# A change to a kernel

A Trainium2 kernel in Tile for eight cores. Each change is traced through the code before it is run; then its result is given, and at the end why.

## The inputs

From the reference program:

~~~python
kernel_name = 'mk_conv_preact_d2_conv_nchw64_ce596e'
_drawn_inputs = setup_float32
def setup_float32(seed: int = 0):
    np.random.seed(seed)
    _w = jnp.asarray
    def _rec_inputs():
        import jax
        import jax.numpy as jnp
        _gk = jax.random.key(0)
        x = 1.508e-05 + 1 * jax.random.normal(jax.random.fold_in(_gk, 1), (16, 64, 256, 256), jnp.float32)
        return x
    x = _rec_inputs()
    def _L0_conv_setup():
        import jax, jax.numpy as jnp
        import numpy as np
        from jax import lax
        EPS = 1e-08
        def _depthwise_sobel(x):
            c = x.shape[1]
            kx = jnp.array([[-1.0, 0.0, 1.0], [-2.0, 0.0, 2.0], [-1.0, 0.0, 1.0]], dtype=x.dtype)
            ky = jnp.array([[1.0, 2.0, 1.0], [0.0, 0.0, 0.0], [-1.0, -2.0, -1.0]], dtype=x.dtype)
            wx = jnp.tile(kx[None, None], (c, 1, 1, 1))
            wy = jnp.tile(ky[None, None], (c, 1, 1, 1))
            dn = lax.conv_dimension_numbers(x.shape, wx.shape, ('NCHW', 'OIHW', 'NCHW'))
            gx = lax.conv_general_dilated(x, wx, window_strides=(1, 1), padding='SAME', dimension_numbers=dn, feature_group_count=c)
            gy = lax.conv_general_dilated(x, wy, window_strides=(1, 1), padding='SAME', dimension_numbers=dn, feature_group_count=c)
            return jnp.sqrt(gx * gx + gy * gy + EPS)
        key = jax.random.key(0)
        x = jax.random.normal(key, (16, 64, 256, 256), dtype=jnp.float32)
        return {'x': x}
    _L0_conv_all = _L0_conv_setup()
    _L0_conv_in = {k: v for k, v in _L0_conv_all.items() if k in ()}
    del _L0_conv_all
    def _L1_conv_setup():
        import jax, jax.numpy as jnp
        import numpy as np
        NC = 64
        B, H, W = (32, 128, 128)
        key = jax.random.key(0)
        kx, = jax.random.split(key, 1)
        x = jax.random.normal(kx, (B, NC, H, W), dtype=jnp.float32)
        exp_param = jnp.eye(NC, dtype=jnp.float32)[:, :, None, None]
        bias = jnp.zeros((NC, 1, 1), dtype=jnp.float32)
        return {'x': x, 'exp_param': exp_param, 'bias': bias}
    _L1_conv_all = _L1_conv_setup()
    _L1_conv_in = {k: v for k, v in _L1_conv_all.items() if k in ('exp_param', 'bias', )}
    del _L1_conv_all
    return {
        "x": x,
        "L1_conv_exp_param": _L1_conv_in["exp_param"],
        "L1_conv_bias": _L1_conv_in["bias"],
    }
def setup_float32(seed=0):
    import zlib
    import numpy as np
    out = dict(_drawn_inputs(seed))
    spreads = {'L1_conv_bias': (0.0, 0.419)}
    factors = {}
    for name, (base, spread) in spreads.items():
        noise = np.random.default_rng([zlib.crc32(name.encode()), seed]).standard_normal(out[name].shape)
        drawn = base * np.exp(spread * noise) if base else spread * noise
        out[name] = jnp.asarray(drawn.astype(out[name].dtype))
    for name, factor in factors.items():
        out[name] = (out[name] * factor).astype(out[name].dtype)
    return out
def setup_inputs():
    return {k: jnp.asarray(v).astype(jnp.bfloat16) for k, v in setup_float32(0).items()}
~~~

## The kernel

This version passes the check below.

~~~python
import contextlib
import math
import numpy as np
import concourse.bass as bass
import concourse.tile as tile
from concourse import mybir
from concourse.libnrt import get_dma_mask_from_physical, logical_to_physical_core_id
BF = mybir.dt.bfloat16
F32 = mybir.dt.float32
AF = mybir.ActivationFunctionType
ALU = mybir.AluOpType
NB = 16
C = 64
W = 256
RPC = 32
HR = 16
WP = W + 2
NPX = HR * W
CH = 2048
NCH = NPX // CH
ND = 3
NG = 4
NX = 4
DEPTH = 3
GROUPS = [list(range(8))]
def input_shard_spec():
    return {}
def _tables():
    ident = np.eye(128, dtype=np.float32)
    ch = np.arange(128) % C
    grp = (ch[:, None] // 2 == ch[None, :] // 2).astype(np.float32) / 32.0
    flags = np.ones((8, 128, 2), dtype=np.float32)
    flags[0, :64, 0] = 0.0
    flags[7, 64:, 1] = 0.0
    return ident, grp, flags
def _credit_signals():
    table = [()] * 128
    for base in range(0, 128, 8):
        zero = logical_to_physical_core_id(base, 0)
        to = []
        for q in range(1, 8):
            one = logical_to_physical_core_id(base + q, 0)
            mask = get_dma_mask_from_physical(zero, one)
            engines = [e for e in range(16) if mask >> e & 1]
            to.append((one, engines[q % len(engines)]))
        table[zero] = tuple(to)
    return tuple(table)
def kernel(tc: tile.TileContext, ins: dict, outs: list) -> None:
    nc = tc.nc
    x = ins["x"]
    out = outs[0]
    ident_np, grp_np, flags_np = _tables()
    signals = _credit_signals()
    ident_d = nc.inline_tensor(ident_np, name="ident_tab")
    grp_d = nc.inline_tensor(grp_np, name="grp_tab")
    flags_d = nc.inline_tensor(flags_np, name="flags_tab")
    pid = nc.sync.partition_id()
    row0 = nc.sync.snap(pid * RPC)
    rtop = nc.sync.snap((pid * RPC + 255) % 256)
    rbot = nc.sync.snap((pid * RPC + RPC) % 256)
    with contextlib.ExitStack() as es:
        cp = es.enter_context(tc.sbuf_pool(name="const", bufs=1))
        wp = es.enter_context(tc.sbuf_pool(name="wp", bufs=3))
        yp = es.enter_context(tc.sbuf_pool(name="yp", bufs=2))
        x1p = es.enter_context(tc.sbuf_pool(name="x1p", bufs=4))
        sp = es.enter_context(tc.sbuf_pool(name="small", bufs=3))
        lp = es.enter_context(tc.sbuf_pool(name="land", bufs=1))
        pp = es.enter_context(tc.psum_pool(name="pp", bufs=3))
        ps = es.enter_context(tc.psum_pool(name="ps", bufs=2))
        xbs = [lp.tile([128, HR + 2, WP], BF, name="xt%d" % k) for k in range(NX)]
        stage = lp.tile([128, HR + 2, WP], BF, name="stage")
        lands = [lp.tile([128, 7, CH], BF, name="land%d" % k) for k in range(ND)]
        gaths = [lp.tile([128, 8, 4], F32, name="gath%d" % k) for k in range(NG)]
        shared = [t[:] for t in (*lands, *gaths, *xbs)]
        nsems = NB + 2 + 2 * NB * NCH - ND + 2 * NX
        cc = es.enter_context(tc.collective(replica_groups=GROUPS, shared_outs=shared, sems=nsems))
        es.enter_context(tc.manual_schedule())
        xsems, xcreds = cc.sems[:NX], cc.sems[NX : 2 * NX]
        sems = iter(cc.sems[2 * NX :])
        xts = {}
        def load(i):
            xt = xbs[i % NX]
            nc.sync.dma_start(out=xt[0:64, 1:18, 1:257], in_=x[i, :, bass.ds(row0, 17), :])
            nc.sync.dma_start(out=xt[64:128, 0:17, 1:257], in_=x[i, :, bass.ds(row0 + 15, 17), :])
            nc.sync.dma_start(out=xt[0:64, 0:1, 1:257], in_=x[i, :, bass.ds(rtop, 1), :])
            nc.sync.dma_start(out=xt[64:128, 17:18, 1:257], in_=x[i, :, bass.ds(rbot, 1), :])
            xts[i] = xt
        def load_static(dst, i, r):
            lo, hi = RPC * r, RPC * r + RPC
            a = 1 if r == 0 else 0
            nc.sync.dma_start(out=dst[0:64, a:18, 1:257], in_=x[i, :, lo - 1 + a : lo + 17, :])
            b = 17 if r == 7 else 18
            nc.sync.dma_start(out=dst[64:128, 0:b, 1:257], in_=x[i, :, lo + 15 : lo + 15 + b, :])
        def load_late(i):
            xt = xbs[i % NX]
            xsem, xcred = xsems[i % NX], xcreds[i % NX]
            for arm in tc.SwitchCoreId([mybir.EngineType.Pool, mybir.EngineType.SP], n=128):
                r = arm.logical % 8
                base = arm.logical - r
                one = logical_to_physical_core_id(base + 1, arm.node_id_4)
                zero = logical_to_physical_core_id(base, arm.node_id_4)
                if r == 0:
                    cc.remote_sem_update(
                        xcred, pid=one % 8, routing_id=arm.pa.rid,
                        dma_engine_mask=get_dma_mask_from_physical(arm.pa.phys, one), release=[xt[:]],
                    )
                    inc = bin(get_dma_mask_from_physical(one, zero)).count("1")
                    cc.wait_inc(xsem, inc, acquire=[xt[:]])
                    continue
                load_static(xt, i, r)
                if r == 1:
                    load_static(stage, i, 0)
                    inc = bin(get_dma_mask_from_physical(zero, one)).count("1")
                    cc.wait_inc(xcred, inc, block_collective=True)
                    cc.remote_dma(
                        xt[:], stage[:], remote_sem=xsem, pid=zero % 8, routing_id=arm.pa.rid,
                        dma_engine_mask=get_dma_mask_from_physical(arm.pa.phys, zero),
                    )
                else:
                    cc.wait_entry_barrier(synchronizes=[xt[:]])
            xts[i] = xt
        idf = cp.tile([128, 128], F32, name="idf")
        grp = cp.tile([128, 128], F32, name="grp")
        fl = cp.tile([128, 2], F32, name="fl")
        ebd = cp.tile([128, 128], BF, name="ebd")
        bias_b = cp.tile([128, 1], BF, name="bias_b")
        bias = cp.tile([128, 1], F32, name="bias")
        nfl = cp.tile([128, 2], F32, name="nfl")
        zer = cp.tile([128, HR + 2, 2], BF, name="zer")
        eps8 = cp.tile([128, 1], F32, name="eps8")
        eps5 = cp.tile([128, 1], F32, name="eps5")
        lnt = cp.tile([128, 1], F32, name="lnt")
        warm = cp.tile([128, 512], BF, name="warm")
        wt = {v: cp.tile([128, 128], BF, name="w%d" % int(v + 2)) for v in (1.0, 2.0, -1.0, -2.0)}
        dts = [cp.tile([128, HR, WP], BF, name="d%d" % k) for k in range(2)]
        nc.scalar.dma_start(out=idf[:], in_=ident_d[:, :])
        load(0)
        nc.scalar.dma_start(out=grp[:], in_=grp_d[:, :])
        nc.sync.dma_start(out=fl[:], in_=flags_d[bass.ds(pid, 1), :, :].rearrange("a p f -> (a p) f"))
        nc.vector.memset(ebd[:], 0.0)
        e2 = ins["L1_conv_exp_param"].rearrange("i j a b -> i (j a b)")
        bi = ins["L1_conv_bias"].rearrange("c a b -> c (a b)")
        for h in range(2):
            nc.scalar.dma_start(out=bias_b[h * 64 : h * 64 + 64, :], in_=bi)
            nc.scalar.dma_start(out=ebd[h * 64 : h * 64 + 64, h * 64 : h * 64 + 64], in_=e2)
        nc.vector.memset(zer[:], 0.0)
        nc.vector.memset(stage[:, 0, :], 0.0)
        nc.vector.memset(stage[:, :, 0:258:257], 0.0)
        nc.vector.memset(eps8[:], 1e-8)
        nc.vector.memset(eps5[:], 1e-5)
        nc.vector.memset(lnt[:], math.log(0.1))
        for k in range(2):
            nc.vector.memset(dts[k][:, :, 0:258:257], 0.0)
        for v in wt:
            nc.vector.tensor_scalar(out=wt[v][:], in0=idf[:], scalar1=v, scalar2=None, op0=ALU.mult)
        nc.vector.tensor_scalar(out=nfl[:], in0=fl[:], scalar1=-1.0, scalar2=1.0, op0=ALU.mult, op1=ALU.add)
        nc.vector.tensor_copy(out=bias[:], in_=bias_b[:])
        nex = [0]
        def exchange(st):
            gath = gaths[nex[0] % NG]
            nex[0] += 1
            sem = next(sems)
            inc = cc.remote_dma_broadcast_einops(gath[:], st[:], remote_sem=sem, repeat="R p f -> S p R f")
            cc.wait_inc(sem, inc, acquire=[gath[:]])
            return gath
        def totals(gath, k):
            tot = ps.tile([128, 8, 2], F32, name="sm", tag="sm")
            nc.tensor.matmul(tot[:], grp[:], gath[:, :, k : k + 2], start=True, stop=True)
            return tot
        def moments(tot, sc):
            nc.vector.tensor_reduce(
                out=sc[:, 0:2], in_=tot[:].rearrange("p r f -> p f r"), axis=mybir.AxisListType.X, op=ALU.add
            )
            nc.vector.scalar_tensor_tensor(
                out=sc[:, 2:3], in0=sc[:, 0:1], scalar=sc[:, 0:1], in1=sc[:, 1:2], op0=ALU.mult, op1=ALU.subtract
            )
        def pack(bn, st, k):
            nc.vector.bn_aggr(out=st[:, k : k + 2], in_=bn[:])
            nc.vector.scalar_tensor_tensor(
                out=st[:, k + 1 : k + 2], in0=st[:, k : k + 1], scalar=st[:, k : k + 1], in1=st[:, k + 1 : k + 2],
                op0=ALU.mult, op1=ALU.add,
            )
        ps_of, sqs, bn1s, bn2s, g1, g2, scs, x1s, sc2s, exs, lss, t1s, t2s = {}, {}, {}, {}, {}, {}, {}, {}, {}, {}, {}, {}, {}
        def stats1(i, k):
            if k == 0:
                bn1s[i] = sp.tile([128, 8, 6], F32, name="bn1")
            nc.vector.bn_stats(out=bn1s[i][:, k, :], in_=xts[i][:, 1 + 2 * k : 3 + 2 * k, 1:257])
        def d_main(i, eng, r0=1, r1=15):
            xt, d = xts[i], dts[i % 2]
            eng.tensor_tensor(out=d[:, r0:r1, 1:257], in0=xt[:, r0:r1, 1:257], in1=xt[:, r0 + 2 : r1 + 2, 1:257], op=ALU.subtract)
        def tot1(i):
            t1s[i] = totals(g1.pop(i), 2)
        def head1(i):
            xt, d = xts[i], dts[i % 2]
            sc = sp.tile([128, 8], F32, name="sc1")
            moments(t1s.pop(i), sc)
            nc.vector.tensor_scalar(out=sc[:, 5:7], in0=nfl[:], scalar1=sc[:, 0:1], scalar2=None, op0=ALU.mult)
            nc.vector.tensor_scalar(out=xt[:, :, 0:258:257], in0=zer[:], scalar1=sc[:, 0:1], scalar2=None, op0=ALU.add)
            nc.vector.tensor_scalar(out=xt[:, 0, 1:257], in0=xt[:, 0, 1:257], scalar1=fl[:, 0:1], scalar2=sc[:, 5:6], op0=ALU.mult, op1=ALU.add)
            nc.vector.tensor_scalar(out=xt[:, 17, 1:257], in0=xt[:, 17, 1:257], scalar1=fl[:, 1:2], scalar2=sc[:, 6:7], op0=ALU.mult, op1=ALU.add)
            nc.vector.tensor_tensor(out=d[:, 0:16:15, 1:257], in0=xt[:, 0:16:15, 1:257], in1=xt[:, 2:18:15, 1:257], op=ALU.subtract)
            nc.vector.tensor_scalar(out=sc[:, 3:4], in0=sc[:, 2:3], scalar1=-1.0, scalar2=1e-5, op0=ALU.mult, op1=ALU.add)
            nc.vector.reciprocal(out=sc[:, 4:5], in_=sc[:, 3:4])
            scs[i] = sc
        def conv(i, k):
            xt, d = xts[i], dts[i % 2]
            p = pp.tile([128, 1024], F32, name="p", tag="p")
            r = 2 * k
            gx, gy = p[:, 0:512], p[:, 512:1024]
            taps = [
                (gx, 1.0, xt[:, r : r + 2, 2:258], True, False),
                (gx, 1.0, xt[:, r + 2 : r + 4, 2:258], False, False),
                (gy, 1.0, d[:, r : r + 2, 0:256], True, False),
                (gy, 1.0, d[:, r : r + 2, 2:258], False, False),
                (gy, 2.0, d[:, r : r + 2, 1:257], False, True),
                (gx, 2.0, xt[:, r + 1 : r + 3, 2:258], False, False),
                (gx, -1.0, xt[:, r : r + 2, 0:256], False, False),
                (gx, -1.0, xt[:, r + 2 : r + 4, 0:256], False, False),
                (gx, -2.0, xt[:, r + 1 : r + 3, 0:256], False, True),
            ]
            for o, w, src, st, sp_ in taps:
                nc.tensor.matmul(o, wt[w][:], src, start=st, stop=sp_)
            ps_of[i, k] = p
        def square(i, k):
            sq = wp.tile([128, 1024], BF, name="sq")
            nc.scalar.activation(out=sq[:], in_=ps_of.pop((i, k))[:], func=AF.Square)
            sqs[i, k] = sq
        def add(i, k):
            sq = sqs.pop((i, k))
            if k == 0:
                x1s[i] = x1p.tile([128, NPX], BF, name="x1")
                bn2s[i] = sp.tile([128, 8, 6], F32, name="bn2")
            nc.vector.tensor_tensor(out=x1s[i][:, k * 512 : k * 512 + 512], in0=sq[:, 0:512], in1=sq[:, 512:1024], op=ALU.add)
        def mag_ln(i, q):
            ls = wp.tile([128, 1024], F32, name="ls", bufs=2)
            s = x1s[i][:, q * 1024 : q * 1024 + 1024]
            nc.scalar.activation(out=ls[:], in_=s, func=AF.Ln, scale=scs[i][:, 4:5], bias=eps8[:])
            lss[i, q] = ls
        def mag_exp(i, q):
            nc.scalar.activation(out=x1s[i][:, q * 1024 : q * 1024 + 1024], in_=lss.pop((i, q))[:], func=AF.Exp, scale=0.5)
        def x1_pair(i, q):
            s = x1s[i][:, q * 1024 : q * 1024 + 1024]
            s3 = s.rearrange("p (r w) -> p r w", w=W)
            nc.vector.tensor_tensor(out=s3, in0=s3, in1=xts[i][:, 1 + 4 * q : 5 + 4 * q, 1:257], op=ALU.add)
        def stats2(i, k):
            nc.vector.bn_stats(out=bn2s[i][:, k, :], in_=x1s[i][:, k * 512 : k * 512 + 512])
        def front_end(i):
            st = sp.tile([128, 4], F32, name="st")
            if not (0 <= i < NB - 2):
                nc.vector.memset(st[:], 0.0)
            if i >= 0:
                pack(bn2s.pop(i), st, 0)
            if i + 2 < NB:
                pack(bn1s.pop(i + 2), st, 2)
            g2[i] = g1[i + 2] = exchange(st)
        def tot2(i):
            t2s[i] = totals(g2.pop(i), 0)
        def back_moments(i):
            sc2s[i] = sp.tile([128, 8], F32, name="sc2")
            moments(t2s.pop(i), sc2s[i])
        def back_scales(i):
            sc = sc2s[i]
            nc.scalar.activation(out=sc[:, 4:5], in_=sc[:, 2:3], func=AF.Ln, scale=-1.0, bias=eps5[:])
            nc.scalar.activation(out=sc[:, 7:8], in_=sc[:, 4:5], func=AF.Exp, scale=0.5, bias=lnt[:])
            nc.scalar.activation(out=sc[:, 6:7], in_=sc[:, 4:5], func=AF.Exp, scale=-0.5)
        def back_shift(i):
            sc = sc2s[i]
            nc.vector.tensor_tensor(out=sc[:, 1:2], in0=sc[:, 7:8], in1=sc[:, 0:1], op=ALU.subtract)
        ys = {}
        def back_y(i, q):
            sc = sc2s[i]
            y = yp.tile([128, 1024], BF, name="y")
            x1c = x1s[i][:, q * 1024 : q * 1024 + 1024]
            nc.vector.tensor_scalar(out=y[:], in0=x1c, scalar1=sc[:, 1:2], scalar2=sc[:, 7:8], op0=ALU.add, op1=ALU.max)
            ys[i, q] = y
        def back_bias(i, q):
            x1c = x1s[i][:, q * 1024 : q * 1024 + 1024]
            nc.vector.tensor_scalar(out=x1c, in0=x1c, scalar1=bias[:], scalar2=None, op0=ALU.add)
        def back_ln(i, q):
            y = ys[i, q]
            nc.scalar.activation(out=y[:], in_=y[:], func=AF.Ln, scale=sc2s[i][:, 6:7])
        def back_mm(i, q):
            y = ys.pop((i, q))
            p = pp.tile([128, 1024], F32, name="p", tag="p")
            for a in (0, 512):
                nc.tensor.matmul(p[:, a : a + 512], ebd[:], y[:, a : a + 512], start=True, stop=True)
            ps_of[i, q, "b"] = p
        def back_exp(i, q):
            ex = wp.tile([128, 1024], BF, name="ex")
            nc.scalar.activation(out=ex[:], in_=ps_of.pop((i, q, "b"))[:], func=AF.Exp)
            exs[i, q] = ex
        def back_o(i, q):
            x1c = x1s[i][:, q * 1024 : q * 1024 + 1024]
            nc.vector.tensor_tensor(out=x1c, in0=exs.pop((i, q))[:], in1=x1c, op=ALU.add)
        out_v = out.rearrange("b c (R q r) w -> b q c R (r w)", R=8, q=4)
        nsend = [0]
        done = {}
        def send(i, c):
            o = x1s[i][:, c * CH : (c + 1) * CH]
            n = nsend[0]
            nsend[0] += 1
            land = lands[n % ND]
            sem = next(sems)
            credit = None
            if n >= ND:
                credit = next(sems)
                cc.remote_sem_update_broadcast(credit, signals=signals, release=[land[:]])
            for arm in tc.SwitchCoreId([mybir.EngineType.Pool, mybir.EngineType.SP], n=128):
                r = arm.logical % 8
                base = arm.logical - r
                if credit is not None:
                    cc.wait_inc(credit, 1, block_collective=True)
                if r:
                    tgt = logical_to_physical_core_id(base, arm.node_id_4)
                    cc.remote_dma(
                        land[:, r - 1, :], o, remote_sem=sem, pid=tgt % 8, routing_id=arm.pa.rid,
                        dma_engine_mask=get_dma_mask_from_physical(arm.pa.phys, tgt),
                    )
                    continue
                me = arm.pa.phys
                inc = 0
                for q in range(1, 8):
                    src = logical_to_physical_core_id(base + q, arm.node_id_4)
                    inc += bin(get_dma_mask_from_physical(src, me)).count("1")
                cc.wait_inc(sem, inc, acquire=[land[:]])
                stores = []
                for h in range(2):
                    stores.append(nc.sync.dma_start(out=out_v[i, h * 2 + c, :, 0, :], in_=o[h * 64 : h * 64 + 64, :]))
                for p0 in range(0, 128, 32):
                    h, c0 = p0 // 64, p0 % 64
                    stores.append(nc.sync.dma_start(out=out_v[i, h * 2 + c, c0 : c0 + 32, 1:8, :], in_=land[p0 : p0 + 32, :, :]))
                for one in stores:
                    mine = done.setdefault(base, [])
                    if len(mine) >= DEPTH:
                        tc.add_manual_dep(
                            one.ins, mine[-DEPTH].ins.name,
                            mybir.DependencyInfo(mybir.DependencyClass.Sync, mybir.DependencyReason.DATA),
                            reason="few stores queued",
                        )
                    mine.append(one)
        nc.scalar.preload_act_table_set("natural_log_exp_and_others")
        load(1)
        nc.vector.memset(warm[:], 0.0)
        for _ in range(6):
            p = pp.tile([128, 1024], F32, name="p", tag="p")
            for a in (0, 512):
                nc.tensor.matmul(p[:, a : a + 512], wt[1.0][:], warm[:], start=True, stop=True)
        d_main(0, nc.gpsimd, 1, 9)
        for k in range(8):
            stats1(0, k)
        front_end(-2)
        d_main(0, nc.vector, 9, 15)
        load(2)
        for k in range(3):
            stats1(1, k)
        tot1(0)
        head1(0)
        for k in range(3, 8):
            stats1(1, k)
        plan = []
        def at(key, fn, *args):
            plan.append((key, len(plan), fn, args))
        at(0.5, front_end, -1)
        for i in range(NB):
            t = 8 * i
            first = i == 0
            for k in range(8):
                at(t + k, conv, i, k)
                at(t + k + (0.9 if first else 1.0), square, i, k)
                at(t + k + (0.95 if first else 2.0), add, i, k)
                if i + 2 < NB:
                    at(t + k + (0.98 if first else 0.9), stats1, i + 2, k)
            for q in range(4):
                at(t + 2 * q + (1.96 if first else 3.1), mag_ln, i, q)
                at(t + 2 * q + (1.96 if first else 4.1), mag_exp, i, q)
                at(t + 2 * q + (1.97 if first else 5.1), x1_pair, i, q)
                at(t + 2 * q + (1.97 if first else 5.2), stats2, i, 2 * q)
                at(t + 2 * q + (1.97 if first else 5.3 if q == 3 else 6.1), stats2, i, 2 * q + 1)
            at(t + (8.2 if first else 11.7), front_end, i)
            if i + 1 < NB:
                at(t + 5.95, tot1, i + 1)
                at(t + 6.4, head1, i + 1)
                at(t + 1.0, d_main, i + 1, nc.gpsimd)
            if i + 3 < NB:
                at(t + 3.75, load if i + 3 < NX else load_late, i + 3)
            if first:
                start, step, lat = 11.4, 0.5, (0.0, 0.1, 0.1, 0.6, 0.8, 1.1)
                pre = (-0.4, -0.3, -0.2, -0.1)
            else:
                start, step, lat = t + 14 + 2 * (i > 3), 2, (-0.5, 0.15, 0.05, 0.95, 1.3, 2.05)
                pre = (-1.8, -1.5, -1.1, -0.7)
            for dt, fn in zip(pre, (tot2, back_moments, back_scales, back_shift)):
                at(start + dt, fn, i)
            for q in range(4):
                for dt, fn in zip(lat, (back_y, back_bias, back_ln, back_mm, back_exp, back_o)):
                    at(start + step * q + dt, fn, i, q)
            for c in range(NCH):
                at(start + step * (2 * c + 1) + lat[5] + 0.05, send, i, c)
        for _, _, fn, args in sorted(plan, key=lambda one: one[:2]):
            fn(*args)
~~~

## The check

Each version is built for the chip and then run in the instruction-level simulator with its race detector on. The run must end, and the outputs must be finite and agree with the reference within bounds. A version can fail by a data race, a semaphore race, a deadlock, NaN or inf, wrong values, a read of memory that it has not written, or a refusal by the build. The simulator fills memory that was never written with NaN and refuses most reads of bytes that still belong to an earlier tile. Tile gives a tile its slot at its first write; tiles of one tag take their slots in the order in which the code first writes them, while other ready work may be reordered; a deadlock over slots is found when the kernel is built.

## Change 1, to the kernel above

~~~diff
--- before.py
+++ after.py
@@ -22,6 +22,7 @@
 NG = 4
 NX = 4
 DEPTH = 3
+HALVES = ((0, 0), (NB - 1, NCH - 1))
 GROUPS = [list(range(8))]
 def input_shard_spec():
     return {}
@@ -72,18 +73,28 @@
         lands = [lp.tile([128, 7, CH], BF, name="land%d" % k) for k in range(ND)]
         gaths = [lp.tile([128, 8, 4], F32, name="gath%d" % k) for k in range(NG)]
         shared = [t[:] for t in (*lands, *gaths, *xbs)]
-        nsems = NB + 2 + 2 * NB * NCH - ND + 2 * NX
+        nsems = NB + 2 + 2 * NB * NCH - ND + 2 * NX + len(HALVES)
         cc = es.enter_context(tc.collective(replica_groups=GROUPS, shared_outs=shared, sems=nsems))
         es.enter_context(tc.manual_schedule())
         xsems, xcreds = cc.sems[:NX], cc.sems[NX : 2 * NX]
         sems = iter(cc.sems[2 * NX :])
         xts = {}
-        def load(i):
+        def load(i, behind=None):
             xt = xbs[i % NX]
-            nc.sync.dma_start(out=xt[0:64, 1:18, 1:257], in_=x[i, :, bass.ds(row0, 17), :])
-            nc.sync.dma_start(out=xt[64:128, 0:17, 1:257], in_=x[i, :, bass.ds(row0 + 15, 17), :])
-            nc.sync.dma_start(out=xt[0:64, 0:1, 1:257], in_=x[i, :, bass.ds(rtop, 1), :])
-            nc.sync.dma_start(out=xt[64:128, 17:18, 1:257], in_=x[i, :, bass.ds(rbot, 1), :])
+            cut = (0, 8, 17) if i == 0 else (0, 17)
+            dmas = []
+            for a, b in zip(cut, cut[1:]):
+                dmas.append(nc.sync.dma_start(out=xt[0:64, 1 + a : 1 + b, 1:257], in_=x[i, :, bass.ds(row0 + a, b - a), :]))
+                dmas.append(nc.sync.dma_start(out=xt[64:128, 1 + a : b + (b < 17), 1:257], in_=x[i, :, bass.ds(row0 + 16 + a, b - a - (b == 17)), :]))
+            dmas.append(nc.sync.dma_start(out=xt[0:64, 0:1, 1:257], in_=x[i, :, bass.ds(rtop, 1), :]))
+            dmas.append(nc.sync.dma_start(out=xt[64:128, 0:1, 1:257], in_=x[i, :, bass.ds(row0 + 15, 1), :]))
+            dmas.append(nc.sync.dma_start(out=xt[64:128, 17:18, 1:257], in_=x[i, :, bass.ds(rbot, 1), :]))
+            if behind is not None:
+                tc.add_manual_dep(
+                    dmas[0].ins, behind.ins.name,
+                    mybir.DependencyInfo(mybir.DependencyClass.Sync, mybir.DependencyReason.DATA),
+                    reason="the exchange goes first",
+                )
             xts[i] = xt
         def load_static(dst, i, r):
             lo, hi = RPC * r, RPC * r + RPC
@@ -176,7 +187,7 @@
             )
         def pack(bn, st, k):
             nc.vector.bn_aggr(out=st[:, k : k + 2], in_=bn[:])
-            nc.vector.scalar_tensor_tensor(
+            return nc.vector.scalar_tensor_tensor(
                 out=st[:, k + 1 : k + 2], in0=st[:, k : k + 1], scalar=st[:, k : k + 1], in1=st[:, k + 1 : k + 2],
                 op0=ALU.mult, op1=ALU.add,
             )
@@ -250,9 +261,11 @@
                 nc.vector.memset(st[:], 0.0)
             if i >= 0:
                 pack(bn2s.pop(i), st, 0)
+            last = None
             if i + 2 < NB:
-                pack(bn1s.pop(i + 2), st, 2)
+                last = pack(bn1s.pop(i + 2), st, 2)
             g2[i] = g1[i + 2] = exchange(st)
+            return last
         def tot2(i):
             t2s[i] = totals(g2.pop(i), 0)
         def back_moments(i):
@@ -293,16 +306,14 @@
             x1c = x1s[i][:, q * 1024 : q * 1024 + 1024]
             nc.vector.tensor_tensor(out=x1c, in0=exs.pop((i, q))[:], in1=x1c, op=ALU.add)
         out_v = out.rearrange("b c (R q r) w -> b q c R (r w)", R=8, q=4)
-        nsend = [0]
         done = {}
-        def send(i, c):
-            o = x1s[i][:, c * CH : (c + 1) * CH]
-            n = nsend[0]
-            nsend[0] += 1
+        def send(i, c, a=0, b=CH):
+            n = i * NCH + c
+            o = x1s[i][:, c * CH + a : c * CH + b]
             land = lands[n % ND]
             sem = next(sems)
             credit = None
-            if n >= ND:
+            if n >= ND and a == 0:
                 credit = next(sems)
                 cc.remote_sem_update_broadcast(credit, signals=signals, release=[land[:]])
             for arm in tc.SwitchCoreId([mybir.EngineType.Pool, mybir.EngineType.SP], n=128):
@@ -313,7 +324,7 @@
                 if r:
                     tgt = logical_to_physical_core_id(base, arm.node_id_4)
                     cc.remote_dma(
-                        land[:, r - 1, :], o, remote_sem=sem, pid=tgt % 8, routing_id=arm.pa.rid,
+                        land[:, r - 1, a:b], o, remote_sem=sem, pid=tgt % 8, routing_id=arm.pa.rid,
                         dma_engine_mask=get_dma_mask_from_physical(arm.pa.phys, tgt),
                     )
                     continue
@@ -322,13 +333,13 @@
                 for q in range(1, 8):
                     src = logical_to_physical_core_id(base + q, arm.node_id_4)
                     inc += bin(get_dma_mask_from_physical(src, me)).count("1")
-                cc.wait_inc(sem, inc, acquire=[land[:]])
+                cc.wait_inc(sem, inc, acquire=[land[:, :, a:b]])
                 stores = []
                 for h in range(2):
-                    stores.append(nc.sync.dma_start(out=out_v[i, h * 2 + c, :, 0, :], in_=o[h * 64 : h * 64 + 64, :]))
+                    stores.append(nc.sync.dma_start(out=out_v[i, h * 2 + c, :, 0, a:b], in_=o[h * 64 : h * 64 + 64, :]))
                 for p0 in range(0, 128, 32):
                     h, c0 = p0 // 64, p0 % 64
-                    stores.append(nc.sync.dma_start(out=out_v[i, h * 2 + c, c0 : c0 + 32, 1:8, :], in_=land[p0 : p0 + 32, :, :]))
+                    stores.append(nc.sync.dma_start(out=out_v[i, h * 2 + c, c0 : c0 + 32, 1:8, a:b], in_=land[p0 : p0 + 32, :, a:b]))
                 for one in stores:
                     mine = done.setdefault(base, [])
                     if len(mine) >= DEPTH:
@@ -348,9 +359,9 @@
         d_main(0, nc.gpsimd, 1, 9)
         for k in range(8):
             stats1(0, k)
-        front_end(-2)
+        packed = front_end(-2)
         d_main(0, nc.vector, 9, 15)
-        load(2)
+        load(2, packed)
         for k in range(3):
             stats1(1, k)
         tot1(0)
@@ -363,38 +374,45 @@
         at(0.5, front_end, -1)
         for i in range(NB):
             t = 8 * i
-            first = i == 0
+            first, final = i == 0, i == NB - 1
             for k in range(8):
                 at(t + k, conv, i, k)
-                at(t + k + (0.9 if first else 1.0), square, i, k)
-                at(t + k + (0.95 if first else 2.0), add, i, k)
+                at(t + k + 1.0, square, i, k)
+                at(t + k + (1.3 if first else 1.05 if final and k == 7 else 2.0), add, i, k)
                 if i + 2 < NB:
-                    at(t + k + (0.98 if first else 0.9), stats1, i + 2, k)
+                    at(t + k + (0.6 if first else 0.9), stats1, i + 2, k)
             for q in range(4):
-                at(t + 2 * q + (1.96 if first else 3.1), mag_ln, i, q)
-                at(t + 2 * q + (1.96 if first else 4.1), mag_exp, i, q)
-                at(t + 2 * q + (1.97 if first else 5.1), x1_pair, i, q)
-                at(t + 2 * q + (1.97 if first else 5.2), stats2, i, 2 * q)
-                at(t + 2 * q + (1.97 if first else 5.3 if q == 3 else 6.1), stats2, i, 2 * q + 1)
-            at(t + (8.2 if first else 11.7), front_end, i)
+                if first or final:
+                    ks = (8.1, 8.1, 8.15, 8.2, 8.2) if q == 3 else [2 * q + v for v in (3.05, 3.06, 3.6, 3.65, 3.65)]
+                else:
+                    ks = [2 * q + v for v in (3.1, 4.1, 5.1, 5.2, 5.3 if q == 3 else 6.1)]
+                for u, fn, args in zip(
+                    ks, (mag_ln, mag_exp, x1_pair, stats2, stats2), ((i, q), (i, q), (i, q), (i, 2 * q), (i, 2 * q + 1))
+                ):
+                    at(t + u, fn, *args)
+            at(t + (8.25 if first or final else 11.7), front_end, i)
             if i + 1 < NB:
                 at(t + 5.95, tot1, i + 1)
                 at(t + 6.4, head1, i + 1)
                 at(t + 1.0, d_main, i + 1, nc.gpsimd)
             if i + 3 < NB:
                 at(t + 3.75, load if i + 3 < NX else load_late, i + 3)
-            if first:
-                start, step, lat = 11.4, 0.5, (0.0, 0.1, 0.1, 0.6, 0.8, 1.1)
+            if first or final:
+                start, steps, lat = t + 11.4, (0.0, 0.05, 1.5, 1.55), (0.0, 0.3, 0.1, 0.2, 0.3, 0.4)
                 pre = (-0.4, -0.3, -0.2, -0.1)
             else:
-                start, step, lat = t + 14 + 2 * (i > 3), 2, (-0.5, 0.15, 0.05, 0.95, 1.3, 2.05)
+                start, steps, lat = t + (16 if i < NB - 2 else 14), (0, 2, 4, 6), (-0.5, 0.15, 0.05, 0.95, 1.3, 2.05)
                 pre = (-1.8, -1.5, -1.1, -0.7)
             for dt, fn in zip(pre, (tot2, back_moments, back_scales, back_shift)):
                 at(start + dt, fn, i)
             for q in range(4):
                 for dt, fn in zip(lat, (back_y, back_bias, back_ln, back_mm, back_exp, back_o)):
-                    at(start + step * q + dt, fn, i, q)
-            for c in range(NCH):
-                at(start + step * (2 * c + 1) + lat[5] + 0.05, send, i, c)
+                    at(start + steps[q] + dt, fn, i, q)
+                u = start + steps[q] + lat[5] + 0.02
+                c = q // 2
+                if (i, c) in HALVES:
+                    at(u, send, i, c, q % 2 * 1024, q % 2 * 1024 + 1024)
+                elif q % 2:
+                    at(u, send, i, c)
         for _, _, fn, args in sorted(plan, key=lambda one: one[:2]):
             fn(*args)
~~~

### Trace

1. The diff, hunk by hunk.
 - `HALVES` names sends (0,0) and (15,1).
 - `nsems` grows by 2.
 - `load` cuts slot 0's rows at 8 for i = 0, moves row 0 of partitions 64:128 into its own DMA, and takes an optional manual dependency.
 - `pack` and `front_end` return an instruction.
 - `send` derives `n` from (i, c), takes columns a:b, and takes a credit only when `a == 0`.
 - `load(2, packed)` uses the dependency.
 - The plan gets new keys for `square`, `add`, `stats1`, `mag_ln`, `mag_exp`, `x1_pair`, `stats2`, `front_end`, for the back half, and for `send`. Tags touched include `x1`, `sq`, `ls`, `y`, `ex`, `p`, `sm`.

2. Semaphores. Does the iterator run out?
 - Exchanges: -2 to 15, which is 18.
 - Sends: 30 whole and 4 halves, which is 34.
 - Credits: n = 3..31 with `a == 0`, which is 29.
 - The sum is 81; with the 2·NX = 8 set aside it is 89.
 - `NB + 2 + 2 * NB * NCH - ND + 2 * NX + len(HALVES)` is 16+2+64-3+8+2 = 89.
 The counts match.

3. Rows in `load`. Do all 18 rows of both halves get written?
 - For i = 0, partitions 0:64 take 1:9 from row0 (8 rows) and 9:18 from row0+8 (9 rows).
 - Partitions 64:128 take `1 + a : b + (b < 17)`: first 1:9 from row0+16 with count 8, then 9:17 from row0+24 with count 17-8-1 = 8.
 - Row 0 of the lower half comes from row0+15, row 17 from `rbot`, and row 0 of the upper half from `rtop`.
 - For i = 1 and 2 the piece is 1:17 with count 16.
 Shapes agree and nothing is missed.

4. The dependency of `load(2, packed)`. Can SP wait on something that waits on SP? `packed` is the pack of `bn1s[0]`, which needs only slot 0, filled by `load(0)` earlier. No cycle arises.

5. Landing buffers when `n` is no longer a running counter. Is a buffer reused out of order?
 - i = 14 starts at 112+14 = 126, so send (14,0) falls at 126+2+2.07 = 130.07 and (14,1) at 134.07.
 - i = 15 starts at 131.4: (15,0) at 131.4+0.05+0.42 = 131.87, and the halves of (15,1) at 133.32 and 133.37.
 - The order is therefore n = 28, 30, 31, 31, 29.
 - Slots are 1, 0, 1, 1, 2. Slot 0 last held 27 (128.07), slot 1 held 28 (130.07), slot 2 held 26 (124.07).
 Each slot's predecessor is written earlier in the code, and the second half of 31 uses columns 1024:2048 under the credit already waited for. This closes.

6. `gath` reuse. front_end(15) at 128.25 uses index 17 % 4 = 1, last used by front_end(11), whose total `tot2(11)` runs at 88+14.2 = 102.2. `tot2(14)` at 124.2 follows front_end(14) at 123.7. Order holds.

7. The front half's keys, middle image. For i = 5, t = 40: `add` k = 1 at 43, `mag_ln` q = 0 at 43.1; `add` k = 7 at 49, `mag_ln` q = 3 at 40+6+3.1 = 49.1. Each pair of adds precedes its `mag_ln`.

8. Final image, t = 120. `add` k = 7 is at 120+7+1.05 = 128.05, `square` k = 7 at 128.0, and `mag_ln` q = 3 at 128.1. `add` k = 5 at 127 precedes `mag_ln` q = 2 at 127.05. This closes.

9. First image, t = 0. Does each `mag_ln` also follow its adds here? The line is `at(t + k + (1.3 if first else 1.05 if final and k == 7 else 2.0), add, i, k)`, so `first` picks 1.3 for every k, 7 included.
 - k = 1: 2.3, before `mag_ln` q = 0 at 3.05.
 - k = 5: 6.3, before q = 2 at 7.05.
 - k = 6: 7.3.
 - k = 7: 8.3.
 - For q = 3, `ks = (8.1, 8.1, 8.15, 8.2, 8.2)`.
 So the code writes `mag_ln(0,3)` and `mag_exp(0,3)` at 8.1, `x1_pair(0,3)` at 8.15, `stats2(0,6)` and `stats2(0,7)` at 8.2, `front_end(0)` at 8.25, and only then `add(0,7)` at 8.3.

10. What does `mag_ln(0,3)` read? `s = x1s[i][:, q * 1024 : q * 1024 + 1024]` is columns 3072:4096. `add(0,6)` has written 3072:3584. Of the adds, only `add(0,7)` writes columns 3584:4096, via `x1s[i][:, k * 512 : k * 512 + 512]`. Could any other writer fill them earlier? `x1s[0]` is the first tile of pool `x1p` with 4 slots and is created in `add(0,0)`; nothing memsets it, and `mag_exp(0,3)` writes there only after the read. Dependencies are taken from the traced order, so the later add becomes a write after these reads and cannot be moved before them. The bytes are unwritten on every schedule.

11. Consequence. The Ln reads never-written bytes. If the run went on, their NaN would pass through `ls`, the Exp, `x1_pair` and `stats2(0,7)` into the packed moments, and `exchange` would spread it to all cores. The add at 8.3 would afterwards put raw squared sums into those columns, so the values would be wrong as well.

12. Remaining places. In the back half of i = 0, `back_y` at 11.4 and 11.45 uses two `y` slots, both read by `back_mm` (11.6, 11.65) before q = 2 at 12.9. `back_bias` at +0.3 follows `back_y` and precedes `back_o` at +0.4. `x1` slot 0 is taken again by `add(4,0)` at 34, after the last send of i = 0 at 13.37. Nothing earlier fails.

13. Weighing. One fault is certain on every schedule and met early: the last quarter of image 0 is processed before its last add. The NaN and the wrong values follow from that same read. The forecast is a read of memory never written, with NaN as the next likeliest label.

Verdict before the run: it reads memory that it has not written, or goes out of bounds (chance of passing: 3 in 100).

### Result

The version read memory that it had not written, or went out of bounds.

~~~text
concourse.bass_interp.WorkerFailure: Worker process crashed during simulation: 4 (exit code 1), 6 (exit code 1)
Worker 4 raised RuntimeError: Attempt to read data for sbuf tensor x1_283 (id: 43) accessed memory that's partially uninitialized
(The other workers' errors are in this exception's `raised`, and on stderr.)
~~~

## Trying a fix

Steps 9 and 10 found it: the message's tensor x1_283, read while partially uninitialized, is most likely x1s[0], whose columns 3584:4096 `add(0,7)` fills only at 8.3, after `mag_ln(0,3)` at 8.1. That add must come between `square(0,7)` at 8.0 and 8.1, as in the final image.

~~~diff
--- before.py
+++ after.py
@@ -379,5 +379,5 @@
                 at(t + k, conv, i, k)
                 at(t + k + 1.0, square, i, k)
-                at(t + k + (1.3 if first else 1.05 if final and k == 7 else 2.0), add, i, k)
+                at(t + k + (1.05 if (first or final) and k == 7 else 1.3 if first else 2.0), add, i, k)
                 if i + 2 < NB:
                     at(t + k + (0.6 if first else 0.9), stats1, i + 2, k)
~~~

With k = 7 at 8.05, all eight adds of image 0 precede the Ln that reads them, and the final image keeps its keys. No tile, semaphore or store is added. The remaining risk is the late order hidden so far: at 131.5 `back_y(14,3)` needs the slot of `y(15,0)`, whose matmul is written at 131.6. The failing version already built with that order and no cycle follows from it, so a pass is likely. Chance of passing: 85 in 100.

The patched version passed the check.

The run confirms the cure: with `add(0,7)` at 8.05 no unwritten read remains, and no further fault showed; the patched version was not run on a chip. Only the key of that one add moves, from 8.3, so nothing of the change is given up and no order beyond the missing one is added. The final image already had the special case. The order at 131.5 that the forecast feared is borne out by the pass.

## Why change 1 failed

The deciding rule comes from the code and the check: the plan runs its entries in key order, program order sets which write a read sees, and the checker refuses most reads of unwritten SBUF, this Ln's among them. Before the change image 0 was in order, with `add(0,7)` at 7.95 and `mag_ln(0,3)` at 7.96; only the order of the keys counts, not the gap between them.

The result on a chip would be wrong too (not run): Ln would read leftover bytes, the statistics and the exchange would carry what came of them, and the late add would overwrite the columns with raw squared sums.

The trace in hindsight. The trace's forecast was right. Steps 9 and 10 decided it.

The recount holds: 18 exchanges, 34 sends and 29 credits make 81, and 89 with the 8 set aside; the send order 28, 30, 31, 31, 29 and the `load` rows also agree with the code.

Step 13 is loose: the raw squared sums of step 11 come from the late add itself, not from the read; the one late key causes both.

Step 12 passes over the overlap of images 14 and 15, where `back_y(14,3)` at 131.5 takes the `y` slot of image 15's first tile before that tile's matmul is written at 131.6. The failing version reached the simulation, so its build had found no deadlock over slots.

The patched version, which differs from the failing one only in the one line, settles the doubts about semaphore count, row pieces, landing slots and the manual dependency as far as the simulator goes.

To carry over. When a change re-keys a sorted plan, compute for the first, a middle and the last image the key of every writer of a slice against its first reader, the last index included; a special case given to one image may be missing for another that shares its new reader keys.
